# A change to a kernel

A Trainium2 kernel in raw Bass for eight cores. Each change is traced through the code before it is run; then its result is given, and at the end why.

## The inputs

From the reference program:

~~~python
kernel_name = 'mk_cond_seq_d2_seqx_r4_c5be8f'
~~~

The reference program's inputs, by name, type and shape, before any split over the cores:

~~~text
x: float32 [64, 64, 256]
cond_256: float32 [64, 64]
L0_cond_norm_w: float32 [256, 64]
L0_cond_up_w: float32 [2048, 256]
L0_cond_down_w: float32 [256, 1024]
L1_cond_Wd: float32 [128, 256]
L1_cond_bd: float32 [128]
L1_cond_Wu: float32 [256, 128]
L1_cond_bu: float32 [256]
L1_cond_Wdd: float32 [32768, 64]
L1_cond_bdd: float32 [32768]
L1_cond_Wdu: float32 [32768, 64]
L1_cond_bdu: float32 [32768]
~~~

## The kernel

This version passes the check below.

~~~python
from contextlib import ExitStack
import concourse.bass as bass
from concourse import mybir
from concourse.alu_op_type import AluOpType as ALU
ACT = mybir.ActivationFunctionType
AX = mybir.AxisListType
F32 = mybir.dt.float32
F32R = mybir.dt.float32r
BF16 = mybir.dt.bfloat16
CORES = 8
P = 128
BATCH, SEQ, D, C = 64, 64, 256, 64
FF, BN = 1024, 128
LOCAL = BATCH // CORES
TOKENS = LOCAL * SEQ
TILES = TOKENS // P
K = D // P
PER = P // SEQ
FC = FF // P
HALF = FF // 2
PIECES = 4
STEPS = 16
CHUNKS = 2 * BN // STEPS
DOWN_CHUNKS = CHUNKS // 2
SLOTS = 7
COLS = K * LOCAL
TILE = 32
BESIDE = P // TILE
COPIES = 3
GROUPS = ((0, 64), (64, 112), (112, P))
LOW_ON_GPSIMD = ((0, 1),)
LOW_ON_VECTOR = ((0, 0), (1, 0), (1, 1), (2, 0), (2, 1), (3, 0), (3, 1))
ROUND = 12582912.0
QMAX = 127.0
DELTA = 0.1
EPS = 1e-6
TINY = 1e-5
WARM = (4, 6, 2)
KEEP_WARM = (8, 2)
LAST_PIECES = ((0, 8), (8, 4), (12, 4))
PORTIONS = [(c, 0, STEPS) for c in range(CHUNKS - 1)] + [(CHUNKS - 1, first, steps) for first, steps in LAST_PIECES]
assert C * K == P and P * K == D and COLS <= TILE and STEPS * TILE <= HALF
def portions_until(matrix, end):
    return sum(matrix * BN <= c * STEPS + first < matrix * BN + end for c, first, _ in PORTIONS)
def build(nc, x_rows, cond_norm, up_w, down_w, gen_w, shared_rows, up_bias, out):
    with ExitStack() as ctx:
        def sb(name, shape, dt=F32):
            return ctx.enter_context(nc.sbuf_tensor(name, shape, dt))
        def sem(name):
            return ctx.enter_context(nc.semaphore(name))
        x_in = sb("x_in", [P, TILES, D])
        cond_norm_sb = sb("cond_norm_sb", [P, LOCAL + D])
        cond, norm = cond_norm_sb[:, 0:LOCAL], cond_norm_sb[0:C, LOCAL:LOCAL + D]
        cond_blocks = sb("cond_blocks", [P, TILE])
        scale_t = sb("scale_t", [P, K, LOCAL])
        up_hi = sb("up_hi", [P, PIECES, K, HALF], F32R)
        up_lo = sb("up_lo", [P, PIECES, K, HALF], F32R)
        down_q = sb("down_q", [P, FC, D], BF16)
        h_all = sb("h_all", [P, TILES, K, P])
        h_hi = sb("h_hi", [P, TILES, K, P], F32R)
        h_lo = sb("h_lo", [P, TILES, K, P], F32R)
        gelu = sb("gelu", [P, 2, HALF])
        hid = sb("hid", [P, 2, FF])
        quant = sb("quant", [P, 2, FF], BF16)
        quant_t = sb("quant_t", [P, 2, FC, P], BF16)
        meansq = sb("meansq", [P, TILES])
        rms = sb("rms", [P, 5, TILES])
        peak = sb("peak", [P, TILES, 4])
        factor = sb("factor", [P, TILES])
        numbers = sb("numbers", [P, 4])
        weight_sum = sb("weight_sum", [P, 3])
        ident = sb("ident", [P, P])
        ident_b = sb("ident_b", [P, P], BF16)
        ones = sb("ones", [P, P])
        x1 = sb("x1", [P, TILES, D])
        x1_t = sb("x1_t", [P, TILES, K, P])
        columns = sb("columns", [P, COPIES, HALF])
        chunk = sb("chunk", [P, SLOTS, STEPS, P])
        base = sb("base", [P, 2, K, P])
        shared_sb = sb("shared_sb", [P, 4 * D + 1])
        down_bias = shared_sb[:, 4 * D:4 * D + 1]
        up_bias_row = sb("up_bias_row", [1, D])
        up_bias_sb = sb("up_bias_sb", [P, D])
        with ExitStack() as start:
            up_raw = start.enter_context(nc.sbuf_tensor("up_raw", [P, PIECES, K, HALF], F32))
            down_raw = start.enter_context(nc.sbuf_tensor("down_raw", [P, FC, D], F32))
            down_size = start.enter_context(nc.sbuf_tensor("down_size", [P, FC, D], BF16))
            square = start.enter_context(nc.sbuf_tensor("square", [P, D], F32))
        w1 = sb("w1", [P, 2, LOCAL, K, P])
        x1_biased = sb("x1_biased", [P, TILES, D])
        out_sb = sb("out_sb", [P, TILES * D])
        down_relu = sb("down_relu", [P, TOKENS])
        banks = [ctx.enter_context(nc.psum_tensor(f"bank{i}", [P, HALF], F32)) for i in range(4)]
        bank_t = ctx.enter_context(nc.psum_tensor("bank_t", [P, FC, P], BF16))
        bank_y = ctx.enter_context(nc.psum_tensor("bank_y", [P, HALF], F32))
        bank_g = [ctx.enter_context(nc.psum_tensor(f"bank_g{i}", [P, HALF], F32)) for i in range(2)]
        gate_ps, val_ps = [banks[0], banks[2]], [banks[1], banks[3]]
        y_ps, x1_t_ps = [bank[:, 0:D] for bank in (bank_y, *banks[1:4])], bank_y[:, D:2 * D]
        x_t_ps = [bank[:, 0:D] for bank in (*bank_g, *banks[2:4])]
        up_bias_ps = banks[0][:, 0:D]
        down_ps, up_ps = banks[0], banks[1:4]
        cond_norm_in, x_here, down_in, shared_in, up_bias_in = (
            sem(n) for n in ("cond_norm_in", "x_here", "down_in", "shared_in", "up_bias_in"))
        up_in = [sem(f"up_in{n}") for n in range(PIECES)]
        chunk_here = [sem(f"chunk_here{s}") for s in range(SLOTS)]
        last_here = [sem(f"last_here{n}") for n in range(len(LAST_PIECES))]
        cleared, cond_cleared, identf_made, identity_made, ones_made, numbers_made, table_loaded = (
            sem(n) for n in ("cleared", "cond_cleared", "identf_made", "identity_made", "ones_made",
                             "numbers_made", "table_loaded"))
        cond_placed, scale_ready, scale_made = sem("cond_placed"), sem("scale_ready"), sem("scale_made")
        up_hi_made, up_lo_gpsimd, up_lo_vector = sem("up_hi_made"), sem("up_lo_gpsimd"), sem("up_lo_vector")
        weights_summed, weights_total, weight_steps, down_q_made = (
            sem(n) for n in ("weights_summed", "weights_total", "weight_steps", "down_q_made"))
        base_made, up_bias_spread, up_bias_made = (sem(n) for n in ("base_made", "up_bias_spread", "up_bias_made"))
        x_turned, h_scaled, h_hi_made, h_split = (sem(n) for n in ("x_turned", "h_scaled", "h_hi_made", "h_split"))
        squared, rms_steps = sem("squared"), sem("rms_steps")
        gate_ready, val_ready, gelu_done, hid_made = (
            sem(n) for n in ("gate_ready", "val_ready", "gelu_done", "hid_made"))
        peak_steps, hid_rounded, quant_made, quant_turned, quant_copied = (
            sem(n) for n in ("peak_steps", "hid_rounded", "quant_made", "quant_turned", "quant_copied"))
        factor_made, y_ready, x1_made, x1_turned, x1_copied, x1_biased_made = (
            sem(n) for n in ("factor_made", "y_ready", "x1_made", "x1_turned", "x1_copied", "x1_biased_made"))
        portion_made, portion_turned = sem("portion_made"), sem("portion_turned")
        w1_made = [sem(f"w1_{name}_made") for name in ("down", "up")]
        down_ready, relu_done, up_ready, out_made = (
            sem(n) for n in ("down_ready", "relu_done", "up_ready", "out_made"))
        out_stored = [sem(f"out_stored{g}") for g in range(len(GROUPS))]
        RMS_STEPS, PEAK_STEPS = 7, 4
        block = ctx.enter_context(nc.Block())
        def out_cols(g):
            a, b = GROUPS[g]
            return slice(TILES * K * a, TILES * K * b)
        def low_up_block(engine, n, k, made):
            engine.wait_ge(up_hi_made, n * K + k + 1)
            engine.tensor_tensor(up_lo[:, n, k, :], up_raw[:, n, k, :], up_hi[:, n, k, :].bitcast(F32),
                                 ALU.subtract).then_inc(made, 1)
        def place_portion(engine, q):
            c, step, steps = PORTIONS[q]
            matrix, first = c // DOWN_CHUNKS, c % DOWN_CHUNKS * STEPS + step
            cols = slice(first, first + steps)
            made = columns[:, q % COPIES, 0:steps * TILE].rearrange("p (n m) -> p n m", m=TILE)[:, :, 0:COLS]
            shared = base[:, matrix, :, cols].unsqueeze(1).to_broadcast([P, LOCAL, K, steps])
            engine.wait_ge(base_made, 1)
            engine.wait_ge(portion_turned, q + 1)
            engine.tensor_tensor(w1[:, matrix, :, :, cols], made.rearrange("p n (k b) -> p b k n", k=K), shared, ALU.add
                                 ).then_inc(w1_made[matrix], 1)
        @block.sync
        def _(sp):
            def load_up(n):
                sp.dma_start(up_raw[:, n], up_w[n]).then_inc(up_in[n], 16)
            def load_chunk(c):
                slot = c % SLOTS
                if c >= SLOTS:
                    sp.wait_ge(portion_made, c - SLOTS + 1)
                if c < CHUNKS - 1:
                    sp.dma_start(chunk[:, slot], gen_w[c]).then_inc(chunk_here[slot], 16)
                    return
                for (first, steps), here in zip(LAST_PIECES, last_here):
                    piece = slice(first, first + steps)
                    sp.dma_start(chunk[:, slot, piece, :], gen_w[c][:, piece, :]).then_inc(here, 16)
            sp.dma_start(cond_norm_sb[:], cond_norm).then_inc(cond_norm_in, 16)
            load_up(0)
            sp.dma_start(x_in[:], x_rows).then_inc(x_here, 16)
            for n in range(1, PIECES):
                load_up(n)
            load_chunk(0)
            load_chunk(1)
            sp.dma_start(shared_sb[:], shared_rows).then_inc(shared_in, 16)
            sp.dma_start(up_bias_row[:], up_bias).then_inc(up_bias_in, 16)
            sp.dma_start(down_raw[:], down_w).then_inc(down_in, 16)
            for c in range(2, CHUNKS):
                load_chunk(c)
            for g in range(len(GROUPS)):
                sp.wait_ge(out_made, g + 1)
                sp.dma_start(out[:, out_cols(g)], out_sb[:, out_cols(g)]).then_inc(out_stored[g], 16)
            for stored in out_stored:
                sp.wait_ge(stored, 16)
        @block.gpsimd
        def _(pool):
            pool.memset(ones[:], 1.0).then_inc(ones_made, 1)
            minus_half, eps, one_half, magic = (numbers[:, n:n + 1] for n in range(4))
            for place, value in ((minus_half, -0.5), (eps, EPS), (one_half, 1.5), (magic, ROUND)):
                pool.memset(place, value).then_inc(numbers_made, 1)
            pool.memset(ident[:], 0.0).then_inc(cleared, 1)
            pool.wait_ge(cleared, 1)
            pool.affine_select(out=ident[:], in_=ident[:], compare_op=ALU.not_equal, fill=1.0, base=0,
                               pattern=[[-1, P]], channel_multiplier=1).then_inc(identf_made, 1)
            pool.wait_ge(identf_made, 1)
            pool.tensor_copy(ident_b[:], ident[:]).then_inc(identity_made, 1)
            for n, k in LOW_ON_GPSIMD:
                low_up_block(pool, n, k, up_lo_gpsimd)
            v, guess, sq, fix, r = (rms[:, n, :] for n in range(5))
            of_tiles = lambda number: number.to_broadcast([P, TILES])
            pool.wait_ge(numbers_made, 3)
            pool.wait_ge(squared, TILES)
            for n, (result, one, other, op) in enumerate((
                    (v, meansq[:], of_tiles(eps), ALU.add), (guess, v, of_tiles(minus_half), ALU.pow),
                    (sq, guess, guess, ALU.mult), (sq, sq, v, ALU.mult), (fix, sq, of_tiles(minus_half), ALU.mult),
                    (fix, fix, of_tiles(one_half), ALU.add), (r, guess, fix, ALU.mult))):
                if n:
                    pool.wait_ge(rms_steps, n)
                pool.tensor_tensor(result, one, other, op).then_inc(rms_steps, 1)
            for q in range(DOWN_CHUNKS):
                place_portion(pool, q)
            pool.wait_ge(up_bias_made, 1)
            for t in range(TILES):
                pool.wait_ge(x1_made, t + 1)
                pool.tensor_tensor(x1_biased[:, t, :], x1[:, t, :], up_bias_sb[:], ALU.add).then_inc(x1_biased_made, 1)
        @block.scalar
        def _(act):
            def high_up(n):
                act.wait_ge(up_in[n], 16)
                for k in range(K):
                    act.copy(up_hi[:, n, k, :], up_raw[:, n, k, :]).then_inc(up_hi_made, 1)
            def mean_squares(t):
                act.wait_ge(x_here, 16)
                if t:
                    act.wait_ge(squared, t)
                act.activation(square[:], x_in[:, t, :], ACT.Square, scale=D ** -0.5,
                               accum_out=meansq[:, t:t + 1]).then_inc(squared, 1)
            def gelu_half(t, half):
                act.wait_ge(gate_ready, t * 2 + half + 1)
                act.wait_ge(rms_steps, RMS_STEPS)
                if t:
                    act.wait_ge(hid_made, t * 2 + half - 1)
                act.activation(gelu[:, half, :], gate_ps[half][:], ACT.Gelu, scale=rms[:, 4, t:t + 1]
                               ).then_inc(gelu_done, 1)
            def copy_quant(t):
                act.wait_ge(quant_turned, t + 1)
                if t >= 2:
                    act.wait_ge(y_ready, t - 1)
                for n in range(2):
                    blocks = slice(n * FC // 2, (n + 1) * FC // 2)
                    act.copy(quant_t[:, t % 2, blocks, :], bank_t[:, blocks, :]).then_inc(quant_copied, 1)
            def copy_x1(t):
                act.wait_ge(x1_turned, t + 1)
                act.copy(x1_t[:, t].rearrange("p k c -> p (k c)"), x1_t_ps).then_inc(x1_copied, 1)
            def high_h(t):
                act.wait_ge(h_scaled, t + 1)
                act.copy(h_hi[:, t], h_all[:, t]).then_inc(h_hi_made, 1)
            def round_hid(t):
                values = hid[:, t % 2]
                act.wait_ge(peak_steps, (t + 1) * PEAK_STEPS)
                act.activation(values, values, ACT.Identity, scale=peak[:, t, 3:4], bias=magic
                               ).then_inc(hid_rounded, 1)
            magic = numbers[:, 3:4]
            w = down_raw[:].rearrange("p c d -> p (c d)")
            act.wait_ge(numbers_made, 4)
            act.activation(weight_sum[:, 1:2], numbers[:, 0:1], ACT.Gelu).then_inc(table_loaded, 1)
            high_up(0)
            mean_squares(0)
            mean_squares(1)
            high_h(0)
            high_h(1)
            high_up(1)
            mean_squares(2)
            mean_squares(3)
            high_up(2)
            high_up(3)
            gelu_half(0, 0)
            high_h(2)
            gelu_half(0, 1)
            high_h(3)
            gelu_half(1, 0)
            round_hid(0)
            gelu_half(1, 1)
            copy_quant(0)
            gelu_half(2, 0)
            act.wait_ge(down_in, 16)
            act.activation(down_size[:], down_raw[:], ACT.Abs, accum_out=weight_sum[:, 0:1]).then_inc(weights_summed, 1)
            round_hid(1)
            gelu_half(2, 1)
            act.wait_ge(weight_steps, 2)
            act.activation(w, w, ACT.Identity, scale=weight_sum[:, 2:3], bias=magic).then_inc(weight_steps, 1)
            copy_quant(1)
            gelu_half(3, 0)
            round_hid(2)
            gelu_half(3, 1)
            copy_quant(2)
            round_hid(3)
            copy_x1(0)
            copy_x1(1)
            copy_quant(3)
            copy_x1(2)
            copy_x1(3)
            act.wait_ge(up_bias_spread, 1)
            act.copy(up_bias_sb[:], up_bias_ps).then_inc(up_bias_made, 1)
            act.wait_ge(shared_in, 16)
            act.wait_ge(down_ready, 1)
            act.activation(down_relu[:], down_ps[:], ACT.Relu, bias=down_bias).then_inc(relu_done, 1)
        @block.vector
        def _(dve):
            def place_cond():
                dve.memset(cond_blocks[:], 0.0).then_inc(cond_cleared, 1)
                dve.wait_ge(cond_norm_in, 16)
                dve.wait_ge(cond_cleared, 1)
                for k in range(K):
                    rows = slice(k * C, (k + 1) * C)
                    dve.tensor_scalar(cond_blocks[rows, k * LOCAL:(k + 1) * LOCAL], cond[rows, :], DELTA, None,
                                      ALU.mult).then_inc(cond_placed, 1)
            def make_base():
                dve.wait_ge(shared_in, 16)
                dve.scalar_tensor_tensor(out=base[:].rearrange("p m k c -> p (m k c)"), in0=shared_sb[:, 2 * D:4 * D],
                                         scalar=DELTA, in1=shared_sb[:, 0:2 * D], op0=ALU.mult, op1=ALU.add
                                         ).then_inc(base_made, 1)
            def make_scale():
                dve.wait_ge(scale_ready, 1)
                dve.tensor_scalar(scale_t[:].rearrange("p k b -> p (k b)"), bank_y[:, 0:K * LOCAL], 1.0, None,
                                  ALU.add).then_inc(scale_made, 1)
                dve.wait_ge(scale_made, 1)
            def scale_x(t):
                dve.wait_ge(x_turned, t + 1)
                dve.tensor_tensor(h_all[:, t].rearrange("p k (b l) -> p k b l", b=PER),
                                  x_t_ps[t].rearrange("p (k b l) -> p k b l", k=K, b=PER),
                                  scale_t[:, :, t * PER:(t + 1) * PER].unsqueeze(3).to_broadcast([P, K, PER, SEQ]),
                                  ALU.mult).then_inc(h_scaled, 1)
            def low_h(t):
                dve.wait_ge(h_hi_made, t + 1)
                dve.tensor_tensor(h_lo[:, t], h_all[:, t], h_hi[:, t].bitcast(F32), ALU.subtract).then_inc(h_split, 1)
            def gate(t, half):
                dve.wait_ge(gelu_done, t * 2 + half + 1)
                dve.wait_ge(val_ready, t * 2 + half + 1)
                if t >= 2:
                    dve.wait_ge(quant_made, t - 1)
                dve.tensor_tensor(hid[:, t % 2, half * HALF:(half + 1) * HALF], gelu[:, half, :], val_ps[half][:],
                                  ALU.mult).then_inc(hid_made, 1)
            def quantise(t):
                top, clipped, inverse, scale = (peak[:, t, n:n + 1] for n in range(4))
                values, r, done = hid[:, t % 2], rms[:, 4, t:t + 1], t * PEAK_STEPS
                dve.wait_ge(hid_made, t * 2 + 2)
                dve.tensor_reduce(top, values, AX.X, ALU.max, apply_absolute_value=True).then_inc(peak_steps, 1)
                dve.wait_ge(rms_steps, RMS_STEPS)
                dve.wait_ge(peak_steps, done + 1)
                dve.tensor_scalar(clipped, top, r, TINY, ALU.mult, ALU.max).then_inc(peak_steps, 1)
                dve.wait_ge(peak_steps, done + 2)
                dve.reciprocal(inverse, clipped).then_inc(peak_steps, 1)
                dve.wait_ge(peak_steps, done + 3)
                dve.tensor_scalar(scale, inverse, r, QMAX, ALU.mult, ALU.mult).then_inc(peak_steps, 1)
            def clip(t):
                values = hid[:, t % 2]
                dve.wait_ge(hid_rounded, t + 1)
                if t >= 2:
                    dve.wait_ge(quant_turned, t - 1)
                dve.tensor_scalar(quant[:, t % 2], values, ROUND, QMAX, ALU.subtract, ALU.min).then_inc(quant_made, 1)
            def weight_scale():
                mean, inverse = (weight_sum[:, n:n + 1] for n in (1, 2))
                dve.wait_ge(table_loaded, 1)
                dve.wait_ge(weights_total, 1)
                dve.tensor_scalar(mean, bank_y[:, 0:1], 1.0 / (D * FF), TINY, ALU.mult, ALU.max
                                  ).then_inc(weight_steps, 1)
                dve.wait_ge(weight_steps, 1)
                dve.reciprocal(inverse, mean).then_inc(weight_steps, 1)
            def clip_weights():
                w, w_q = (tensor[:].rearrange("p c d -> p (c d)") for tensor in (down_raw, down_q))
                dve.wait_ge(weight_steps, 3)
                dve.tensor_scalar(w_q, w, ROUND, 1.0, ALU.subtract, ALU.min).then_inc(weight_steps, 1)
                dve.wait_ge(weight_steps, 4)
                dve.tensor_scalar(w_q, w_q, -1.0, None, ALU.max).then_inc(down_q_made, 1)
            def residual(t):
                dve.wait_ge(peak_steps, t * PEAK_STEPS + 2)
                dve.tensor_scalar(factor[:, t:t + 1], peak[:, t, 1:2], weight_sum[:, 1:2], 1.0 / QMAX,
                                  ALU.mult, ALU.mult).then_inc(factor_made, 1)
                dve.wait_ge(factor_made, t + 1)
                dve.wait_ge(x_here, 16)
                dve.wait_ge(y_ready, t + 1)
                dve.scalar_tensor_tensor(out=x1[:, t, :], in0=y_ps[t], scalar=factor[:, t:t + 1], in1=x_in[:, t, :],
                                         op0=ALU.mult, op1=ALU.add).then_inc(x1_made, 1)
            def turn_portion(q):
                cols = slice(0, PORTIONS[q][2] * TILE)
                dve.wait_ge(portion_made, q + 1)
                if q >= COPIES:
                    matrix, n = divmod(q - COPIES, DOWN_CHUNKS)
                    dve.wait_ge(w1_made[matrix], n + 1)
                dve.transpose(columns[:, q % COPIES, cols], bank_g[q % 2][:, cols]).then_inc(portion_turned, 1)
            def finish(g):
                a, b = GROUPS[g]
                dve.wait_ge(x1_biased_made, TILES)
                dve.wait_ge(up_ready, g + 1)
                dve.tensor_tensor(out_sb[:, out_cols(g)].rearrange("p (t k c) -> p t k c", t=TILES, k=K),
                                  up_ps[g][:, 0:TILES * K * (b - a)].rearrange("p (t k c) -> p t k c", t=TILES, k=K),
                                  x1_biased[:].rearrange("p t (k c) -> p t k c", k=K)[:, :, :, a:b],
                                  ALU.add).then_inc(out_made, 1)
            place_cond()
            make_scale()
            low_up_block(dve, *LOW_ON_VECTOR[0], up_lo_vector)
            scale_x(0)
            scale_x(1)
            low_h(0)
            scale_x(2)
            low_h(1)
            scale_x(3)
            for n, k in LOW_ON_VECTOR[1:]:
                low_up_block(dve, n, k, up_lo_vector)
            gate(0, 0)
            low_h(2)
            low_h(3)
            gate(0, 1)
            quantise(0)
            turn_portion(0)
            gate(1, 0)
            make_base()
            clip(0)
            gate(1, 1)
            quantise(1)
            turn_portion(1)
            gate(2, 0)
            weight_scale()
            clip(1)
            turn_portion(2)
            gate(2, 1)
            quantise(2)
            turn_portion(3)
            clip_weights()
            gate(3, 0)
            clip(2)
            turn_portion(4)
            gate(3, 1)
            quantise(3)
            residual(0)
            residual(1)
            turn_portion(5)
            clip(3)
            turn_portion(6)
            residual(2)
            turn_portion(7)
            residual(3)
            for q in range(DOWN_CHUNKS, 13):
                turn_portion(q)
                place_portion(dve, q)
            finish(0)
            turn_portion(13)
            place_portion(dve, 13)
            turn_portion(14)
            turn_portion(15)
            place_portion(dve, 14)
            turn_portion(16)
            place_portion(dve, 15)
            turn_portion(17)
            place_portion(dve, 16)
            place_portion(dve, 17)
            finish(1)
            finish(2)
        @block.tensor
        def _(pe):
            def up_product(t, half):
                for n, (bank, ready, used) in enumerate(((gate_ps[half], gate_ready, gelu_done),
                                                         (val_ps[half], val_ready, hid_made))):
                    piece = 2 * half + n
                    pe.wait_ge(h_split, t + 1)
                    if t:
                        pe.wait_ge(used, t * 2 + half - 1)
                    for k in range(K):
                        if t == 0 and (piece, k) in LOW_ON_GPSIMD:
                            pe.wait_ge(up_lo_gpsimd, LOW_ON_GPSIMD.index((piece, k)) + 1)
                        elif t == 0:
                            pe.wait_ge(up_lo_vector, LOW_ON_VECTOR.index((piece, k)) + 1)
                        hi, lo = h_hi[:, t, k, :], h_lo[:, t, k, :]
                        pe.matmul(bank[:], lo, up_hi[:, piece, k, :], start=(k == 0), stop=False)
                        pe.matmul(bank[:], hi, up_lo[:, piece, k, :], start=False, stop=False)
                        last = pe.matmul(bank[:], hi, up_hi[:, piece, k, :], start=False, stop=(k == K - 1))
                    last.then_inc(ready, 1)
            def turn_x(t):
                for k in range(K):
                    cols = slice(k * P, (k + 1) * P)
                    last = pe.transpose(x_t_ps[t][:, cols], x_in[:, t, cols], ident[:])
                last.then_inc(x_turned, 1)
            def turn_quant(t):
                pe.wait_ge(quant_made, t + 1)
                if t:
                    pe.wait_ge(quant_copied, t * 2)
                for c in range(FC):
                    last = pe.transpose(bank_t[:, c, :], quant[:, t % 2, c * P:(c + 1) * P], ident_b[:])
                last.then_inc(quant_turned, 1)
            def down_project(t):
                if t:
                    pe.wait_ge(gelu_done, 2 * TILES)
                    pe.wait_ge(hid_made, 2 * TILES)
                for c in range(FC):
                    if c % (FC // 2) == 0:
                        pe.wait_ge(quant_copied, t * 2 + 1 + c // (FC // 2))
                    last = pe.matmul(y_ps[t], quant_t[:, t % 2, c, :], down_q[:, c, :], start=(c == 0), stop=(c == FC - 1))
                last.then_inc(y_ready, 1)
            def turn_x1(t):
                pe.wait_ge(x1_made, t + 1)
                if t:
                    pe.wait_ge(x1_copied, t)
                for k in range(K):
                    last = pe.transpose(x1_t_ps[:, k * P:(k + 1) * P], x1[:, t, k * P:(k + 1) * P], ident[:])
                last.then_inc(x1_turned, 1)
            def make_portion(q):
                c, first, steps = PORTIONS[q]
                slot = c % SLOTS
                if c < CHUNKS - 1:
                    pe.wait_ge(chunk_here[slot], 16 * (c // SLOTS + 1))
                else:
                    pe.wait_ge(last_here[LAST_PIECES.index((first, steps))], 16)
                if q >= 2:
                    pe.wait_ge(portion_turned, q - 1)
                for n in range(BESIDE):
                    own = slice(n * TILE, (n + 1) * TILE)
                    last = pe.matmul(bank_g[q % 2][own, 0:steps * TILE], cond_blocks[:],
                                     chunk[:, slot, first:first + steps, own], start=True, stop=True,
                                     tile_position=(0, n * TILE))
                last.then_inc(portion_made, 1)
            def adapter_down():
                pe.wait_ge(w1_made[0], portions_until(0, BN))
                pe.wait_ge(x1_copied, TILES)
                pe.wait_ge(up_bias_made, 1)
                for b in range(LOCAL):
                    t, tokens = b // PER, slice(b % PER * SEQ, (b % PER + 1) * SEQ)
                    for k in range(K):
                        last = pe.matmul(down_ps[:, b * SEQ:(b + 1) * SEQ], w1[:, 0, b, k, :], x1_t[:, t, k, tokens],
                                         start=(k == 0), stop=(k == K - 1))
                last.then_inc(down_ready, 1)
            def adapter_up(g):
                first, end = GROUPS[g]
                cols = K * (end - first)
                pe.wait_ge(relu_done, 1)
                pe.wait_ge(x1_made, TILES)
                pe.wait_ge(w1_made[1], portions_until(1, end))
                for b in range(LOCAL):
                    t, rows = b // PER, slice(b % PER * SEQ, (b % PER + 1) * SEQ)
                    last = pe.matmul(up_ps[g][rows, t * cols:(t + 1) * cols], down_relu[:, b * SEQ:(b + 1) * SEQ],
                                     w1[:, 1, b, :, first:end], start=True, stop=True)
                last.then_inc(up_ready, 1)
            def warm(products):
                for _ in range(products):
                    pe.matmul(banks[0][:, 0:P], ones[:], ones[:], start=True, stop=True)
            pe.wait_ge(ones_made, 1)
            warm(WARM[0])
            pe.wait_ge(cond_norm_in, 16)
            for k in range(K):
                last = pe.matmul(bank_y[:, k * LOCAL:(k + 1) * LOCAL], norm[:, k * P:(k + 1) * P], cond[0:C, :],
                                 start=True, stop=True)
            last.then_inc(scale_ready, 1)
            warm(WARM[1])
            pe.wait_ge(identf_made, 1)
            pe.wait_ge(x_here, 16)
            for t in range(TILES):
                turn_x(t)
            warm(WARM[2])
            up_product(0, 0)
            pe.wait_ge(h_scaled, TILES)
            up_product(0, 1)
            pe.wait_ge(cond_placed, K)
            make_portion(0)
            up_product(1, 0)
            pe.wait_ge(identity_made, 1)
            up_product(1, 1)
            make_portion(1)
            turn_quant(0)
            up_product(2, 0)
            make_portion(2)
            pe.wait_ge(weights_summed, 1)
            pe.wait_ge(scale_made, 1)
            pe.matmul(bank_y[:, 0:1], ones[:], weight_sum[:, 0:1], start=True, stop=True).then_inc(weights_total, 1)
            up_product(2, 1)
            make_portion(3)
            turn_quant(1)
            up_product(3, 0)
            make_portion(4)
            up_product(3, 1)
            make_portion(5)
            turn_quant(2)
            pe.wait_ge(gelu_done, 2 * TILES)
            pe.wait_ge(up_bias_in, 16)
            pe.matmul(up_bias_ps, ones[0:1, :], up_bias_row[:], start=True, stop=True).then_inc(up_bias_spread, 1)
            pe.wait_ge(down_q_made, 1)
            down_project(0)
            down_project(1)
            make_portion(6)
            turn_x1(0)
            turn_x1(1)
            down_project(2)
            turn_quant(3)
            make_portion(7)
            turn_x1(2)
            down_project(3)
            make_portion(8)
            turn_x1(3)
            make_portion(9)
            adapter_down()
            make_portion(10)
            make_portion(11)
            make_portion(12)
            adapter_up(0)
            make_portion(13)
            warm(KEEP_WARM[0])
            make_portion(14)
            warm(KEEP_WARM[1])
            for q in range(15, len(PORTIONS)):
                make_portion(q)
            adapter_up(1)
            adapter_up(2)
def shared_layouts(np, up_w, down_w, wd, bd, wu, bu, wdd, bdd, wdu, bdu):
    chunks = lambda a: a.reshape(P, DOWN_CHUNKS, STEPS, P).transpose(1, 0, 2, 3)
    down_gen = chunks(wdd.reshape(BN, K, P, C).transpose(1, 3, 0, 2))
    up_gen = chunks(wdu.reshape(K, P, BN, C).transpose(0, 3, 1, 2))
    down_rows = lambda a: a.reshape(BN, K, P).transpose(2, 1, 0)
    up_rows = lambda a: a.reshape(K, P, BN).transpose(2, 0, 1)
    both = lambda a, b: np.stack([down_rows(a), up_rows(b)], axis=1)
    halves = up_w.reshape(2, 2, HALF, K, P)[::-1].transpose(1, 0, 4, 3, 2)
    return {
        "up_w": halves.reshape(PIECES, P, K, HALF),
        "down_w": down_w.reshape(D, FC, P).transpose(2, 1, 0),
        "gen_w": np.concatenate([down_gen, up_gen]),
        "shared_rows": np.concatenate([both(wd, wu).reshape(P, 2 * D), both(bdd, bdu).reshape(P, 2 * D), bd.reshape(BN, 1)],
                                      axis=1),
        "up_bias": bu.reshape(1, D),
    }
def core_layouts(np, x, cond, norm_w):
    return {
        "x_rows": x.reshape(TILES, P, D).transpose(1, 0, 2),
        "cond_norm": np.tile(np.concatenate([cond.T, norm_w.T], axis=1), (K, 1)),
    }
def kernel(x, cond_256, L0_cond_norm_w, L0_cond_up_w, L0_cond_down_w, L1_cond_Wd, L1_cond_bd, L1_cond_Wu,
           L1_cond_bu, L1_cond_Wdd, L1_cond_bdd, L1_cond_Wdu, L1_cond_bdu):
    import numpy as np
    import concourse.bacc as bacc
    from concourse.bass_utils import run_bass_kernel_spmd
    x, cond = np.asarray(x), np.asarray(cond_256)
    norm_w = np.asarray(L0_cond_norm_w)
    weights = [np.asarray(a) for a in (L0_cond_up_w, L0_cond_down_w, L1_cond_Wd, L1_cond_bd,
                                       L1_cond_Wu, L1_cond_bu, L1_cond_Wdd, L1_cond_bdd, L1_cond_Wdu, L1_cond_bdu)]
    shared = {name: np.ascontiguousarray(a) for name, a in shared_layouts(np, *weights).items()}
    cores = []
    for core in range(CORES):
        own = slice(core * LOCAL, (core + 1) * LOCAL)
        arrays = {name: np.ascontiguousarray(a) for name, a in core_layouts(np, x[own], cond[own], norm_w).items()}
        cores.append({**arrays, **shared})
    nc = bacc.Bacc("TRN2", target_bir_lowering=False, num_devices=1)
    args = {name: nc.dram_tensor(f"in_{name}", a.shape, mybir.dt.from_np(a.dtype), kind="ExternalInput").ap()
            for name, a in cores[0].items()}
    out = nc.dram_tensor("out", [P, TILES * D], F32, kind="ExternalOutput").ap()
    build(nc, **args, out=out)
    r = run_bass_kernel_spmd(nc, [{f"in_{name}": a for name, a in arrays.items()} for arrays in cores],
                             core_ids=list(range(CORES)))
    def joined(made):
        parts = [made[:, TILES * K * a:TILES * K * b].reshape(P, TILES, K, b - a) for a, b in GROUPS]
        return np.concatenate(parts, axis=3).transpose(1, 0, 2, 3).reshape(LOCAL, SEQ, D)
    return np.concatenate([joined(r.results[core]["out"]) for core in range(CORES)])
~~~

## The check

Each version is built for the chip and then run in the instruction-level simulator with its race detector on. The run must end, and the outputs must be finite and agree with the reference within bounds. A version can fail by a data race, a semaphore race, a deadlock, NaN or inf, wrong values, a read of memory that it has not written, or a refusal by the build. The simulator fills memory that was never written with NaN and refuses most reads of bytes that still belong to an earlier tile. The race detector takes semaphore waits and drains, with what follows from them, as order. Queue order serves between TensorE's matmuls and transposes, except in the row-tile case below; on another engine it does not order a compute instruction's write after an earlier compute instruction's read, whatever the distance. It also counts as data races, when nothing orders them, two engines on one PSUM bank and 32-partition quadrant, reads included; two matmuls from different row tiles of one tiling mode into one bank and quadrant; and two Pool instructions in which different Q7 cores both read or both write the same 16 partitions, the cores being counted from each operand's start partition. A wait on an engine's compute instruction covers its earlier compute instructions. Most reads of SBUF or PSUM bytes last written under another tensor's name are refused, padding included.

## Change 1, to the kernel above

~~~diff
--- before.py
+++ after.py
@@ -27,7 +27,7 @@
 TILE = 32
 BESIDE = P // TILE
 COPIES = 3
-GROUPS = ((0, 64), (64, 112), (112, P))
+GROUPS = ((0, 64), (64, 96), (96, P))
 LOW_ON_GPSIMD = ((0, 1),)
 LOW_ON_VECTOR = ((0, 0), (1, 0), (1, 1), (2, 0), (2, 1), (3, 0), (3, 1))
 ROUND = 12582912.0
@@ -35,10 +35,12 @@
 DELTA = 0.1
 EPS = 1e-6
 TINY = 1e-5
-WARM = (4, 6, 2)
-KEEP_WARM = (8, 2)
+WARM = (4, 6)
 LAST_PIECES = ((0, 8), (8, 4), (12, 4))
+DIRECT = CHUNKS - 1
 PORTIONS = [(c, 0, STEPS) for c in range(CHUNKS - 1)] + [(CHUNKS - 1, first, steps) for first, steps in LAST_PIECES]
+PLACED_ON_VECTOR = (8, 9, 11, *range(13, len(PORTIONS)))
+HALVES = 2
 assert C * K == P and P * K == D and COLS <= TILE and STEPS * TILE <= HALF
 def portions_until(matrix, end):
     return sum(matrix * BN <= c * STEPS + first < matrix * BN + end for c, first, _ in PORTIONS)
@@ -62,7 +64,7 @@
         gelu = sb("gelu", [P, 2, HALF])
         hid = sb("hid", [P, 2, FF])
         quant = sb("quant", [P, 2, FF], BF16)
-        quant_t = sb("quant_t", [P, 2, FC, P], BF16)
+        quant_t = sb("quant_t", [P, TILES, FC, P], BF16)
         meansq = sb("meansq", [P, TILES])
         rms = sb("rms", [P, 5, TILES])
         peak = sb("peak", [P, TILES, 4])
@@ -97,8 +99,9 @@
         gate_ps, val_ps = [banks[0], banks[2]], [banks[1], banks[3]]
         y_ps, x1_t_ps = [bank[:, 0:D] for bank in (bank_y, *banks[1:4])], bank_y[:, D:2 * D]
         x_t_ps = [bank[:, 0:D] for bank in (*bank_g, *banks[2:4])]
-        up_bias_ps = banks[0][:, 0:D]
-        down_ps, up_ps = banks[0], banks[1:4]
+        up_bias_ps = x1_t_ps
+        direct_ps = [bank_y, bank_g[1], bank_g[0]]
+        down_ps, up_ps = [banks[0], bank_y], banks[1:4]
         cond_norm_in, x_here, down_in, shared_in, up_bias_in = (
             sem(n) for n in ("cond_norm_in", "x_here", "down_in", "shared_in", "up_bias_in"))
         up_in = [sem(f"up_in{n}") for n in range(PIECES)]
@@ -121,7 +124,7 @@
         factor_made, y_ready, x1_made, x1_turned, x1_copied, x1_biased_made = (
             sem(n) for n in ("factor_made", "y_ready", "x1_made", "x1_turned", "x1_copied", "x1_biased_made"))
         portion_made, portion_turned = sem("portion_made"), sem("portion_turned")
-        w1_made = [sem(f"w1_{name}_made") for name in ("down", "up")]
+        placed_gpsimd, placed_vector = sem("placed_gpsimd"), sem("placed_vector")
         down_ready, relu_done, up_ready, out_made = (
             sem(n) for n in ("down_ready", "relu_done", "up_ready", "out_made"))
         out_stored = [sem(f"out_stored{g}") for g in range(len(GROUPS))]
@@ -134,16 +137,26 @@
             engine.wait_ge(up_hi_made, n * K + k + 1)
             engine.tensor_tensor(up_lo[:, n, k, :], up_raw[:, n, k, :], up_hi[:, n, k, :].bitcast(F32),
                                  ALU.subtract).then_inc(made, 1)
-        def place_portion(engine, q):
+        def wait_placed(engine, portions):
+            on_vector = sum(q < portions for q in PLACED_ON_VECTOR)
+            if portions > on_vector:
+                engine.wait_ge(placed_gpsimd, portions - on_vector)
+            if on_vector:
+                engine.wait_ge(placed_vector, on_vector)
+        def place_portion(engine, q, placed):
             c, step, steps = PORTIONS[q]
             matrix, first = c // DOWN_CHUNKS, c % DOWN_CHUNKS * STEPS + step
             cols = slice(first, first + steps)
-            made = columns[:, q % COPIES, 0:steps * TILE].rearrange("p (n m) -> p n m", m=TILE)[:, :, 0:COLS]
+            if q >= DIRECT:
+                engine.wait_ge(portion_made, q + 1)
+                made = direct_ps[q - DIRECT][:, 0:steps * COLS].rearrange("p (n m) -> p n m", m=COLS)
+            else:
+                engine.wait_ge(portion_turned, q + 1)
+                made = columns[:, q % COPIES, 0:steps * TILE].rearrange("p (n m) -> p n m", m=TILE)[:, :, 0:COLS]
             shared = base[:, matrix, :, cols].unsqueeze(1).to_broadcast([P, LOCAL, K, steps])
             engine.wait_ge(base_made, 1)
-            engine.wait_ge(portion_turned, q + 1)
             engine.tensor_tensor(w1[:, matrix, :, :, cols], made.rearrange("p n (k b) -> p b k n", k=K), shared, ALU.add
-                                 ).then_inc(w1_made[matrix], 1)
+                                 ).then_inc(placed, 1)
         @block.sync
         def _(sp):
             def load_up(n):
@@ -161,12 +174,12 @@
             sp.dma_start(cond_norm_sb[:], cond_norm).then_inc(cond_norm_in, 16)
             load_up(0)
             sp.dma_start(x_in[:], x_rows).then_inc(x_here, 16)
+            sp.dma_start(up_bias_row[:], up_bias).then_inc(up_bias_in, 16)
             for n in range(1, PIECES):
                 load_up(n)
             load_chunk(0)
             load_chunk(1)
             sp.dma_start(shared_sb[:], shared_rows).then_inc(shared_in, 16)
-            sp.dma_start(up_bias_row[:], up_bias).then_inc(up_bias_in, 16)
             sp.dma_start(down_raw[:], down_w).then_inc(down_in, 16)
             for c in range(2, CHUNKS):
                 load_chunk(c)
@@ -201,11 +214,14 @@
                     pool.wait_ge(rms_steps, n)
                 pool.tensor_tensor(result, one, other, op).then_inc(rms_steps, 1)
             for q in range(DOWN_CHUNKS):
-                place_portion(pool, q)
+                place_portion(pool, q, placed_gpsimd)
             pool.wait_ge(up_bias_made, 1)
             for t in range(TILES):
                 pool.wait_ge(x1_made, t + 1)
                 pool.tensor_tensor(x1_biased[:, t, :], x1[:, t, :], up_bias_sb[:], ALU.add).then_inc(x1_biased_made, 1)
+            for q in range(DOWN_CHUNKS, len(PORTIONS)):
+                if q not in PLACED_ON_VECTOR:
+                    place_portion(pool, q, placed_gpsimd)
         @block.scalar
         def _(act):
             def high_up(n):
@@ -227,11 +243,9 @@
                                ).then_inc(gelu_done, 1)
             def copy_quant(t):
                 act.wait_ge(quant_turned, t + 1)
-                if t >= 2:
-                    act.wait_ge(y_ready, t - 1)
                 for n in range(2):
                     blocks = slice(n * FC // 2, (n + 1) * FC // 2)
-                    act.copy(quant_t[:, t % 2, blocks, :], bank_t[:, blocks, :]).then_inc(quant_copied, 1)
+                    act.copy(quant_t[:, t, blocks, :], bank_t[:, blocks, :]).then_inc(quant_copied, 1)
             def copy_x1(t):
                 act.wait_ge(x1_turned, t + 1)
                 act.copy(x1_t[:, t].rearrange("p k c -> p (k c)"), x1_t_ps).then_inc(x1_copied, 1)
@@ -264,6 +278,8 @@
             gelu_half(1, 0)
             round_hid(0)
             gelu_half(1, 1)
+            act.wait_ge(up_bias_spread, 1)
+            act.copy(up_bias_sb[:], up_bias_ps).then_inc(up_bias_made, 1)
             copy_quant(0)
             gelu_half(2, 0)
             act.wait_ge(down_in, 16)
@@ -279,15 +295,15 @@
             copy_quant(2)
             round_hid(3)
             copy_x1(0)
+            copy_quant(3)
             copy_x1(1)
-            copy_quant(3)
             copy_x1(2)
             copy_x1(3)
-            act.wait_ge(up_bias_spread, 1)
-            act.copy(up_bias_sb[:], up_bias_ps).then_inc(up_bias_made, 1)
             act.wait_ge(shared_in, 16)
-            act.wait_ge(down_ready, 1)
-            act.activation(down_relu[:], down_ps[:], ACT.Relu, bias=down_bias).then_inc(relu_done, 1)
+            for half in range(HALVES):
+                cols = slice(half * TOKENS // HALVES, (half + 1) * TOKENS // HALVES)
+                act.wait_ge(down_ready, half + 1)
+                act.activation(down_relu[:, cols], down_ps[half][:, 0:TOKENS // HALVES], ACT.Relu, bias=down_bias).then_inc(relu_done, 1)
         @block.vector
         def _(dve):
             def place_cond():
@@ -369,8 +385,7 @@
                 cols = slice(0, PORTIONS[q][2] * TILE)
                 dve.wait_ge(portion_made, q + 1)
                 if q >= COPIES:
-                    matrix, n = divmod(q - COPIES, DOWN_CHUNKS)
-                    dve.wait_ge(w1_made[matrix], n + 1)
+                    wait_placed(dve, q - COPIES + 1)
                 dve.transpose(columns[:, q % COPIES, cols], bank_g[q % 2][:, cols]).then_inc(portion_turned, 1)
             def finish(g):
                 a, b = GROUPS[g]
@@ -417,28 +432,29 @@
             gate(3, 1)
             quantise(3)
             residual(0)
+            clip(3)
+            turn_portion(5)
             residual(1)
-            turn_portion(5)
-            clip(3)
             turn_portion(6)
             residual(2)
             turn_portion(7)
             residual(3)
-            for q in range(DOWN_CHUNKS, 13):
-                turn_portion(q)
-                place_portion(dve, q)
+            turn_portion(8)
+            place_portion(dve, 8, placed_vector)
+            turn_portion(9)
+            place_portion(dve, 9, placed_vector)
+            turn_portion(10)
+            turn_portion(11)
+            place_portion(dve, 11, placed_vector)
+            turn_portion(12)
+            turn_portion(13)
+            place_portion(dve, 13, placed_vector)
             finish(0)
-            turn_portion(13)
-            place_portion(dve, 13)
             turn_portion(14)
-            turn_portion(15)
-            place_portion(dve, 14)
-            turn_portion(16)
-            place_portion(dve, 15)
-            turn_portion(17)
-            place_portion(dve, 16)
-            place_portion(dve, 17)
+            place_portion(dve, 14, placed_vector)
             finish(1)
+            for q in range(DIRECT, len(PORTIONS)):
+                place_portion(dve, q, placed_vector)
             finish(2)
         @block.tensor
         def _(pe):
@@ -478,7 +494,7 @@
                 for c in range(FC):
                     if c % (FC // 2) == 0:
                         pe.wait_ge(quant_copied, t * 2 + 1 + c // (FC // 2))
-                    last = pe.matmul(y_ps[t], quant_t[:, t % 2, c, :], down_q[:, c, :], start=(c == 0), stop=(c == FC - 1))
+                    last = pe.matmul(y_ps[t], quant_t[:, t, c, :], down_q[:, c, :], start=(c == 0), stop=(c == FC - 1))
                 last.then_inc(y_ready, 1)
             def turn_x1(t):
                 pe.wait_ge(x1_made, t + 1)
@@ -494,6 +510,13 @@
                     pe.wait_ge(chunk_here[slot], 16 * (c // SLOTS + 1))
                 else:
                     pe.wait_ge(last_here[LAST_PIECES.index((first, steps))], 16)
+                if q >= DIRECT:
+                    pe.wait_ge(portion_turned, DIRECT)
+                    for n in range(steps):
+                        last = pe.matmul(direct_ps[q - DIRECT][:, n * COLS:(n + 1) * COLS], chunk[:, slot, first + n, :],
+                                         cond_blocks[:, 0:COLS], start=True, stop=True)
+                    last.then_inc(portion_made, 1)
+                    return
                 if q >= 2:
                     pe.wait_ge(portion_turned, q - 1)
                 for n in range(BESIDE):
@@ -502,22 +525,21 @@
                                      chunk[:, slot, first:first + steps, own], start=True, stop=True,
                                      tile_position=(0, n * TILE))
                 last.then_inc(portion_made, 1)
-            def adapter_down():
-                pe.wait_ge(w1_made[0], portions_until(0, BN))
-                pe.wait_ge(x1_copied, TILES)
-                pe.wait_ge(up_bias_made, 1)
-                for b in range(LOCAL):
+            def adapter_down(half):
+                wait_placed(pe, portions_until(0, BN))
+                pe.wait_ge(x1_copied, (half + 1) * TILES // HALVES)
+                for b in range(half * LOCAL // HALVES, (half + 1) * LOCAL // HALVES):
                     t, tokens = b // PER, slice(b % PER * SEQ, (b % PER + 1) * SEQ)
                     for k in range(K):
-                        last = pe.matmul(down_ps[:, b * SEQ:(b + 1) * SEQ], w1[:, 0, b, k, :], x1_t[:, t, k, tokens],
+                        last = pe.matmul(down_ps[half][:, b % (LOCAL // HALVES) * SEQ:(b % (LOCAL // HALVES) + 1) * SEQ], w1[:, 0, b, k, :], x1_t[:, t, k, tokens],
                                          start=(k == 0), stop=(k == K - 1))
                 last.then_inc(down_ready, 1)
             def adapter_up(g):
                 first, end = GROUPS[g]
                 cols = K * (end - first)
-                pe.wait_ge(relu_done, 1)
+                pe.wait_ge(relu_done, HALVES)
                 pe.wait_ge(x1_made, TILES)
-                pe.wait_ge(w1_made[1], portions_until(1, end))
+                wait_placed(pe, DOWN_CHUNKS + portions_until(1, end))
                 for b in range(LOCAL):
                     t, rows = b // PER, slice(b % PER * SEQ, (b % PER + 1) * SEQ)
                     last = pe.matmul(up_ps[g][rows, t * cols:(t + 1) * cols], down_relu[:, b * SEQ:(b + 1) * SEQ],
@@ -538,7 +560,9 @@
             pe.wait_ge(x_here, 16)
             for t in range(TILES):
                 turn_x(t)
-            warm(WARM[2])
+            pe.wait_ge(up_bias_in, 16)
+            pe.wait_ge(scale_made, 1)
+            pe.matmul(up_bias_ps, ones[0:1, :], up_bias_row[:], start=True, stop=True).then_inc(up_bias_spread, 1)
             up_product(0, 0)
             pe.wait_ge(h_scaled, TILES)
             up_product(0, 1)
@@ -552,7 +576,7 @@
             up_product(2, 0)
             make_portion(2)
             pe.wait_ge(weights_summed, 1)
-            pe.wait_ge(scale_made, 1)
+            pe.wait_ge(up_bias_made, 1)
             pe.matmul(bank_y[:, 0:1], ones[:], weight_sum[:, 0:1], start=True, stop=True).then_inc(weights_total, 1)
             up_product(2, 1)
             make_portion(3)
@@ -562,35 +586,31 @@
             up_product(3, 1)
             make_portion(5)
             turn_quant(2)
-            pe.wait_ge(gelu_done, 2 * TILES)
-            pe.wait_ge(up_bias_in, 16)
-            pe.matmul(up_bias_ps, ones[0:1, :], up_bias_row[:], start=True, stop=True).then_inc(up_bias_spread, 1)
             pe.wait_ge(down_q_made, 1)
             down_project(0)
+            make_portion(6)
             down_project(1)
-            make_portion(6)
             turn_x1(0)
+            turn_quant(3)
+            down_project(2)
             turn_x1(1)
-            down_project(2)
-            turn_quant(3)
             make_portion(7)
+            down_project(3)
             turn_x1(2)
-            down_project(3)
             make_portion(8)
             turn_x1(3)
+            adapter_down(0)
             make_portion(9)
-            adapter_down()
+            adapter_down(1)
             make_portion(10)
             make_portion(11)
             make_portion(12)
             adapter_up(0)
             make_portion(13)
-            warm(KEEP_WARM[0])
             make_portion(14)
-            warm(KEEP_WARM[1])
-            for q in range(15, len(PORTIONS)):
+            adapter_up(1)
+            for q in range(DIRECT, len(PORTIONS)):
                 make_portion(q)
-            adapter_up(1)
             adapter_up(2)
 def shared_layouts(np, up_w, down_w, wd, bd, wu, bu, wdd, bdd, wdu, bdu):
     chunks = lambda a: a.reshape(P, DOWN_CHUNKS, STEPS, P).transpose(1, 0, 2, 3)
~~~

### Trace

1. The diff in order:
- GROUPS becomes 64/96/128. WARM[2] and KEEP_WARM go. DIRECT=15, PLACED_ON_VECTOR=(8,9,11,13..17) and HALVES=2 arrive.
- quant_t has four slots.
- up_bias_ps moves from banks[0] to bank_y[:,256:512]. direct_ps = bank_y, bank_g[1], bank_g[0]. down_ps = banks[0], bank_y.
- w1_made[2] is replaced by placed_gpsimd and placed_vector, and wait_placed is new.
- place_portion reads PSUM for q>=15.
- The up_bias_row load moves forward, and Pool also places 10 and 12.
- Scalar: the y_ready wait goes, up_bias_sb is copied early, copy_x1(1) and copy_quant(3) swap, and the relu is in halves.
- Vector: turn_portion waits through wait_placed, and the tail order changes.
- Tensor: direct portions, half adapter_down, up-bias matmul early, new order at the tail.

2. Space. quant_t grows from 4096 to 8192 bytes. The long-lived tensors sum to about 160432 bytes per partition, and the start group adds 29696, giving about 190128. That is well under the usable 208 KiB.

3. Overlays. w1 (16384) lies on up_raw, x1_biased and out_sb on down_raw, down_relu on down_size.
- Does any write now come before the old reads? Pool's place 0 waits portion_turned 1, which follows the low_up blocks on Vector. Those waited up_hi_made.
- x1_biased waits `x1_made, t + 1`. residual follows clip_weights, so the early up_bias_made does not matter.
- finish waits x1_biased_made, and down_relu waits down_ready, which follows weights_summed. The overlays stay ordered.

4. Counts of wait_placed. Pool increments for 0..7, 10, 12; Vector for 8, 9, 11, 13..17, both ascending. Each semaphore has one incrementing engine.
- turn 3: portions=1, gpsimd 1.
- turn 11: portions=9, gpsimd 8 and vector 1, so portion 8 has left columns[2].
- turn 13: portions=11, gpsimd 9 and vector 2, covering portion 10.
- turn 14: portions=12, vector 3, covering 11.
No columns slot is overwritten before its read.

5. adapter_up waits. portions_until(1,64)=4, so 12 portions: gpsimd 9, vector 3, which is 8..11 and columns 0..63. For end 96, 6 gives 14: gpsimd 10, vector 4, columns up to 95. For 128, 10 gives 18: gpsimd 10, vector 8. All exact. Group 1 writes 64*4=256 columns of banks[2].

6. Direct portions: is the layout the same? The old path puts cond index j on partitions, then transposes 32x32 blocks, giving columns[m, n*32+j]. The new matmul has lhsT chunk[:,slot,first+n,:] (128x128) and rhs cond_blocks[:,0:16], giving out[m, n*16+j]. The reader splits with m=COLS, so `p n (k b)` is the same. For 8 steps this is 128 columns. Each matmul starts and stops by itself, so start clearing the bank's bits costs nothing: the Trainium skill's PSUM page says bits are cleared, not data.

7. Who still holds the direct banks?
- Portion 15 goes into bank_y. Its last user is adapter_down(1), read by relu half 1. adapter_up(0), earlier in the TensorE queue, waits `relu_done, HALVES`.
- Portion 16 goes into bank_g[1] (portion 13) and 17 into bank_g[0] (portion 14). `pe.wait_ge(portion_turned, DIRECT)` = 15 covers both transposes.
- Only Vector places 15..17, with one PSUM input and base in SBUF, so GpSimd never touches PSUM. Later TensorE writes go to banks[3].

8. Up-bias matmul in bank_y. Before it, `pe.wait_ge(scale_made, 1)` orders Vector's read of the scale product. The Scalar copy waits up_bias_spread. The next TensorE write there is the weight sum, after `pe.wait_ge(up_bias_made, 1)`. The earlier K=64 matmul has completed through scale_made, so the one-row operand causes no row-tile overlap. up_bias_row is covered by up_bias_in. weight_scale reads after weights_total, and down_project(0) waits down_q_made, which is later on Vector. This closes.

9. turn_x1 and down halves. turn_x1(0) writes bank_y after x1_made 1, so residual(0) has finished reading that bank; later residuals read banks[1..3]. adapter_down(0) waits x1_copied 2 and uses tiles 0 and 1, into banks[0], whose gelu reads ended by gelu_done 8 in down_project(1). adapter_down(1) waits x1_copied 4, so Scalar has left bank_y. Output columns b%4*64 match relu's 0:256 per half. down_relu columns 0:256 and 256:512 are both complete at relu_done 2.

10. quant_t. With slot t for each of four tiles there is no reuse, so the removed y_ready wait protects nothing. bank_t is still guarded by quant_copied t*2. The TensorE read of slot t waits 2t+1 and 2t+2.

11. Deadlock in the middle.
- TensorE make 6 needs turned 5 (turns 0..4), all before residual(0).
- Vector's clip(3) needs hid_rounded 4; Scalar reaches it after copy_quant(2), whose turn_quant(2) precedes down_project(0).
- turn 5 needs made 6 and placed 3, already possible.
- residual(1) needs down_project(1), which needs nothing from it.
- turn_x1(0), turn_quant(3), down(2), turn_x1(1) match Scalar's copy_x1(0), copy_quant(3), copy_x1(1).
- make 7 needs turned 6, available after clip(3). residual(2) follows turn 6, which needs make 6.
- make 8 needs turned 7 (turn 6). residual(3) follows turn 7, which needs make 7. turn_x1(3) is then met.
- adapter_down(0) needs Pool's place 7, which needs turn 7.

12. Deadlock at the tail. Pool passes x1_biased once x1_made is 4, then places 10 after turn 10. turn 13 needs that place and make 13. finish(0) needs adapter_up(0), which needs 8, 9, 11 on Vector and 10 on Pool, all earlier. make 14 needs turned 13 (turn 12). adapter_up(1) needs places 12 and 13. turn 14, place 14 and finish(1) follow. make 15 needs turned 15, which precedes finish(1). The last finish needs places 15..17, issued before it. No cycle.

13. Loads. Chunk 15 uses slot 1 and waits portion_made 9, so portion 8 is read. The last pieces keep their own semaphores. Output slices 0:512, 512:768, 768:1024 agree with joined through GROUPS. No use of w1_made, KEEP_WARM or WARM[2] remains.

14. Weighing: no fault was found. The riskiest new access is the direct write of portion 15 into bank_y after its use as second down bank; `pe.wait_ge(relu_done, HALVES)` in adapter_up(0) closes it. The forecast is a pass.

Verdict before the run: it passes the check (chance of passing: 90 in 100).

### Result

The version passed the check. It also gave the right result on a Trainium2 chip.

## Why change 1 passed

A near version failed with a data race:

~~~text
PsumBankConflict: PSUM bank conflict (core 0): PE WRITE(bank_y) and the earlier DVE READ(bank_y) both use PSUM bank 5, partitions 0-31, and nothing orders them: the earlier instruction is DVE instruction #4 and engine PE is only synchronized with DVE instructions through #0.
Prior Instruction I-279 : DVE TensorScalarPtr wait:S[scale_ready]>=1 out=[dt.float32@scale_t_set:[[16, 128], [1, 16]]] in=[dt.float32@bank_y_set:[[512, 128], [1, 16]], 1] op0=AluOpType.add reverse0=False op1=AluOpType.bypass reverse1=False apply_transpose=False is_tensor_scalar_addr=False is_scalar_tensor_tensor=False is_tensor_tensor_scan=False negate_second_output=False  update:S[scale_made]++1
[cut]
~~~

From that version to this one:

~~~diff
--- before.py
+++ after.py
@@ -102,5 +102,5 @@
         up_bias_ps = x1_t_ps
         direct_ps = [bank_y, bank_g[1], bank_g[0]]
-        down_ps, up_ps = banks[0], banks[1:4]
+        down_ps, up_ps = [banks[0], bank_y], banks[1:4]
         cond_norm_in, x_here, down_in, shared_in, up_bias_in = (
             sem(n) for n in ("cond_norm_in", "x_here", "down_in", "shared_in", "up_bias_in"))
@@ -304,5 +304,5 @@
                 cols = slice(half * TOKENS // HALVES, (half + 1) * TOKENS // HALVES)
                 act.wait_ge(down_ready, half + 1)
-                act.activation(down_relu[:, cols], down_ps[:, cols], ACT.Relu, bias=down_bias).then_inc(relu_done, 1)
+                act.activation(down_relu[:, cols], down_ps[half][:, 0:TOKENS // HALVES], ACT.Relu, bias=down_bias).then_inc(relu_done, 1)
         @block.vector
         def _(dve):
@@ -532,5 +532,5 @@
                     t, tokens = b // PER, slice(b % PER * SEQ, (b % PER + 1) * SEQ)
                     for k in range(K):
-                        last = pe.matmul(down_ps[:, b * SEQ:(b + 1) * SEQ], w1[:, 0, b, k, :], x1_t[:, t, k, tokens],
+                        last = pe.matmul(down_ps[half][:, b % (LOCAL // HALVES) * SEQ:(b % (LOCAL // HALVES) + 1) * SEQ], w1[:, 0, b, k, :], x1_t[:, t, k, tokens],
                                          start=(k == 0), stop=(k == K - 1))
                 last.then_inc(down_ready, 1)
@@ -562,4 +562,5 @@
                 turn_x(t)
             pe.wait_ge(up_bias_in, 16)
+            pe.wait_ge(scale_made, 1)
             pe.matmul(up_bias_ps, ones[0:1, :], up_bias_row[:], start=True, stop=True).then_inc(up_bias_spread, 1)
             up_product(0, 0)
@@ -576,5 +577,5 @@
             make_portion(2)
             pe.wait_ge(weights_summed, 1)
-            pe.wait_ge(scale_made, 1)
+            pe.wait_ge(up_bias_made, 1)
             pe.matmul(bank_y[:, 0:1], ones[:], weight_sum[:, 0:1], start=True, stop=True).then_inc(weights_total, 1)
             up_product(2, 1)
@@ -586,5 +587,4 @@
             make_portion(5)
             turn_quant(2)
-            pe.wait_ge(up_bias_made, 1)
             pe.wait_ge(down_q_made, 1)
             down_project(0)
~~~

The up-bias product moved from `banks[0]` late in the queue to `bank_y[:, D:2 * D]` before `up_product(0, 0)`. Just before it, Vector's `make_scale` reads `bank_y[:, 0:K * LOCAL]`. Disjoint columns do not help: the Trainium skill's PSUM page and the check both count bank and quadrant.

`pe.wait_ge(scale_made, 1)` ahead of that matmul makes TensorE wait for the read. The near version had that wait only before the weight-sum matmul, after the up-bias one.

Its message names a PE write to `bank_y` and a DVE read carrying `wait:S[scale_ready]>=1` and `update:S[scale_made]++1`, which is `make_scale`. The PE instruction is cut, but the code leaves only the up-bias matmul: it is the only TensorE write to the bank between the scale product and the old wait. In the kernel before the change, up-bias used `banks[0]`, and the weight-sum matmul had the `scale_made` wait.

`pe.wait_ge(up_bias_made, 1)` now names the Scalar copy before the weight-sum write. In the near version that wait came only before `down_project(0)`, but this was no fault: `pe.wait_ge(weights_summed, 1)` already stood before the weight sum, and the copy is earlier in Scalar's queue than the instruction that raises `weights_summed`, so that wait covers it. The second down half moved to `bank_y` as well, so half 1's products no longer share `banks[0]` with the Scalar read of half 0.

The trace in hindsight. The forecast was right. Step 8 decided it: it put `scale_made` before the up-bias matmul and `up_bias_made` before the weight sum, the order whose first half the near version lacked. Step 9 covered the split down banks. Recounted and agreeing: 160432 + 29696 = 190128 bytes; waits 9 and 3, 10 and 4, 10 and 8 for `adapter_up`; 128 columns for eight direct steps. The pass settles the doubts on the tail's deadlock and on the direct banks. Step 14 ranked portion 15's write as riskiest, and no run shows that one failing.

To carry over. When a matmul moves to an earlier place or another PSUM bank, list the last reader of that bank on every other engine, whatever its columns, and check that the wait on that reader stands before the moved matmul, not before a later one.
